# A change to a kernel

A Trainium2 kernel in Tile for eight cores. Each change is traced through the code before it is run; then its result is given, and at the end why.

## The reference

~~~python
import numpy as np
import jax
import jax.numpy as jnp
def _softmax(x, axis=-1):
    return jax.nn.softmax(x, axis=axis)
def _gelu(x):
    return jax.nn.gelu(x, approximate=True)
def _silu(x):
    return jax.nn.silu(x)
def _sigmoid(x):
    return jax.nn.sigmoid(x)
def _layernorm(x, axis=-1, eps=1e-05):
    m = jnp.mean(x, axis=axis, keepdims=True)
    v = jnp.var(x, axis=axis, keepdims=True)
    return (x - m) / jnp.sqrt(v + eps)
def _scatter_add(tgt, idx, src, axis=0):
    return tgt.at[idx].add(src)
def _segment_sum(src, seg, n):
    return jax.ops.segment_sum(src, seg, n)
kernel_name = 'mk_adaln_d1_jaxref_r4_f33fa8'
def setup_float32(seed: int=0):
    np.random.seed(seed)
    _w = jnp.asarray
    def _L0_attn_setup():
        import jax, jax.numpy as jnp
        import numpy as np
        B, T, C, H = (4, 1024, 512, 16)
        Dh = C // H
        def _feature_map(x):
            return jax.nn.elu(x) + 1.0
        key = jax.random.key(0)
        ks = jax.random.split(key, 7)
        s = 0.02
        return {'x': jax.random.normal(ks[0], (B, T, C), dtype=jnp.float32), 'cos': jax.random.uniform(ks[1], (T, Dh), dtype=jnp.float32), 'sin': jax.random.uniform(ks[2], (T, Dh), dtype=jnp.float32), 'Wq': jax.random.normal(ks[3], (C, C), dtype=jnp.float32) * s, 'Wk': jax.random.normal(ks[4], (C, C), dtype=jnp.float32) * s, 'Wv': jax.random.normal(ks[5], (C, C), dtype=jnp.float32) * s, 'Wo': jax.random.normal(ks[6], (C, C), dtype=jnp.float32) * s}
    _L0_attn_in = _L0_attn_setup()
    def _L0_ffn_setup():
        import jax, jax.numpy as jnp
        import numpy as np
        IN_F, OUT_F = (512, 512)
        N_EXPERTS, RANK, TOP_K = (8, 128, 2)
        key = jax.random.key(0)
        k_x, k_r, k_a, k_b = jax.random.split(key, 4)
        hidden_states = jax.random.normal(k_x, (4, 1024, IN_F), dtype=jnp.float32)
        router_w = jax.random.normal(k_r, (IN_F, N_EXPERTS), dtype=jnp.float32) * IN_F ** (-0.5)
        Wa = jax.random.normal(k_a, (N_EXPERTS, IN_F, RANK), dtype=jnp.float32) * IN_F ** (-0.5)
        Wb = jax.random.normal(k_b, (N_EXPERTS, RANK, OUT_F), dtype=jnp.float32) * RANK ** (-0.5)
        return {'hidden_states': hidden_states, 'router_w': router_w, 'Wa': Wa, 'Wb': Wb}
    _L0_ffn_in = _L0_ffn_setup()
    _L0_c = _w((lambda *s: np.random.randn(*s).astype(np.float32) * 0.05)(2, 512))
    _L0_wmod = _w((lambda *s: np.random.randn(*s).astype(np.float32) * 0.05)(512, 6 * 512) * 512 ** (-0.5))
    _d = {'L0_attn_x': _L0_attn_in['x'], 'L0_attn_cos': _L0_attn_in['cos'], 'L0_attn_sin': _L0_attn_in['sin'], 'L0_attn_Wq': _L0_attn_in['Wq'], 'L0_attn_Wk': _L0_attn_in['Wk'], 'L0_attn_Wv': _L0_attn_in['Wv'], 'L0_attn_Wo': _L0_attn_in['Wo'], 'L0_ffn_router_w': _L0_ffn_in['router_w'], 'L0_ffn_Wa': _L0_ffn_in['Wa'], 'L0_ffn_Wb': _L0_ffn_in['Wb'], 'L0_c': _L0_c, 'L0_wmod': _L0_wmod}
    _x0 = _d['L0_attn_x']
    _d['L0_attn_x'] = jax.random.normal(jax.random.fold_in(jax.random.key(0), 1), (2, 1024, 512), dtype=_x0.dtype)
    del _x0
    return _d
def reference_float32(L0_attn_x, L0_attn_cos, L0_attn_sin, L0_attn_Wq, L0_attn_Wk, L0_attn_Wv, L0_attn_Wo, L0_ffn_router_w, L0_ffn_Wa, L0_ffn_Wb, L0_c, L0_wmod):
    def _L0_attn_ref(x, cos, sin, Wq, Wk, Wv, Wo):
        import jax, jax.numpy as jnp
        import numpy as np
        B, T, C, H = (4, 1024, 512, 16)
        Dh = C // H
        def _feature_map(x):
            return jax.nn.elu(x) + 1.0
        b, t, c = x.shape
        h, dh = (H, c // H)
        def proj(W):
            y = jnp.einsum('btc,oc->bto', x, W)
            return y.reshape(b, t, h, dh).transpose(0, 2, 1, 3)
        q = _feature_map(proj(Wq))
        k = _feature_map(proj(Wk))
        v = proj(Wv)
        kv = jnp.einsum('bhtd,bhte->bhde', k, v)
        z = 1.0 / (jnp.einsum('bhtd,bhd->bht', q, k.sum(axis=2)) + 1e-06)
        out = jnp.einsum('bhtd,bhde,bht->bhte', q, kv, z)
        out = out.transpose(0, 2, 1, 3).reshape(b, t, c)
        return jnp.einsum('btc,oc->bto', out, Wo)
    def _L0_ffn_ref(hidden_states, router_w, Wa, Wb):
        import jax, jax.numpy as jnp
        import numpy as np
        IN_F, OUT_F = (512, 512)
        N_EXPERTS, RANK, TOP_K = (8, 128, 2)
        B, S, D = hidden_states.shape
        x = hidden_states.reshape(-1, D)
        norm = jnp.maximum(jnp.linalg.norm(x, axis=-1, keepdims=True), 1e-12)
        router_logits = x / norm @ router_w
        routing_weights = jax.nn.softmax(router_logits.astype(jnp.float32), axis=-1)
        rw, selected_experts = jax.lax.top_k(routing_weights, TOP_K)
        rw = rw / jnp.sum(rw, axis=-1, keepdims=True)
        rw = rw.astype(hidden_states.dtype)
        combine = jnp.sum(jax.nn.one_hot(selected_experts, N_EXPERTS, dtype=rw.dtype) * rw[..., None], axis=1)
        out = jnp.zeros((x.shape[0], OUT_F), dtype=hidden_states.dtype)
        for e in range(N_EXPERTS):
            out = out + combine[:, e, None] * (x @ Wa[e] @ Wb[e])
        return out.reshape(B, S, OUT_F)
    x = L0_attn_x
    mod = (_silu(L0_c) @ L0_wmod).reshape(L0_c.shape[0], 6, 1, -1)
    sa, ca, ga, sb, cb, gb = (mod[:, 0], mod[:, 1], mod[:, 2], mod[:, 3], mod[:, 4], mod[:, 5])
    ga = (2 * (ga >= 0) - 1) * jnp.maximum(jnp.abs(ga), 0.25)
    gb = (2 * (gb >= 0) - 1) * jnp.maximum(jnp.abs(gb), 0.25)
    h = _layernorm(x, axis=-1) * (1 + ca) + sa
    x = x + ga * _L0_attn_ref(h, L0_attn_cos, L0_attn_sin, L0_attn_Wq, L0_attn_Wk, L0_attn_Wv, L0_attn_Wo)
    h = _layernorm(x, axis=-1) * (1 + cb) + sb
    x = x + gb * _L0_ffn_ref(h, L0_ffn_router_w, L0_ffn_Wa, L0_ffn_Wb)
    return x
_drawn_inputs = setup_float32
def setup_float32(seed=0):
    import zlib
    import numpy as np
    out = dict(_drawn_inputs(seed))
    spreads = {}
    factors = {'L0_attn_Wq': 8.0, 'L0_attn_Wk': 8.0, 'L0_attn_Wv': 6.904, 'L0_attn_Wo': 7.57}
    for name, (base, spread) in spreads.items():
        noise = np.random.default_rng([zlib.crc32(name.encode()), seed]).standard_normal(out[name].shape)
        drawn = base * np.exp(spread * noise) if base else spread * noise
        out[name] = jnp.asarray(drawn.astype(out[name].dtype))
    for name, factor in factors.items():
        out[name] = (out[name] * factor).astype(out[name].dtype)
    return out
def setup_inputs():
    return {k: jnp.asarray(v).astype(jnp.bfloat16) for k, v in setup_float32(0).items()}
def reference(**inputs):
    out = reference_float32(**{k: v.astype(jnp.float32) for k, v in inputs.items()})
    return jax.tree.map(lambda v: v.astype(jnp.bfloat16), out)
~~~

## The kernel

This version passes the check below.

~~~python
import numpy as np
from concourse import mybir, bass
from concourse.libnrt import PhysicalAddress, get_dma_mask_from_physical, logical_to_physical_core_id
F32 = mybir.dt.float32
BF = mybir.dt.bfloat16
ALU = mybir.AluOpType
ACT = mybir.ActivationFunctionType
NE = 8
def input_shard_spec():
    return {
        "L0_attn_x": ("core_a", ("core_b", "hbm"), None),
        "L0_wmod": (None, ("core_a", "core_b", "hbm")),
    }
def _phys(arm, rank):
    base = arm.logical - arm.logical % 8
    return logical_to_physical_core_id((base + rank) % 128, arm.node_id_4, trn_type="TRN2")
def _engines(src, dst, free, n):
    ok = get_dma_mask_from_physical(src, dst) & free
    es = [e for e in range(16) if ok >> e & 1][:n]
    return sum(1 << e for e in es)
def kernel(tc, ins, outs):
    nc = tc.nc
    out = outs[0].rearrange("b t f -> (b t) f")
    pid = nc.sync.partition_id()
    from contextlib import ExitStack
    PE, DVE, AC, POOL, SP = (nc.tensor, nc.vector, nc.scalar, nc.gpsimd, nc.sync)
    with ExitStack() as st:
        sb = st.enter_context(tc.sbuf_pool(name="sb", bufs=1))
        wk = st.enter_context(tc.sbuf_pool(name="wk", bufs=2))
        pp = st.enter_context(tc.psum_pool(name="pp", bufs=6))
        px = st.enter_context(tc.psum_pool(name="px", bufs=1))
        E = mybir.EngineType
        def ps(shape, dt=F32):
            return pp.tile(shape, dt, name="ps", tag="ps")
        c2 = sb.tile([2, 512], BF, name="c2")
        xt = sb.tile([128, 2, 512], BF, name="xt")
        wm = sb.tile([128, 4, 384], BF, name="wm")
        W = {nm: sb.tile([128, 4, 512], BF, name="W" + nm) for nm in "kvqo"}
        rw = sb.tile([128, 4, 8], BF, name="rw")
        wa = [sb.tile([128, 2, 4, 128], BF, name=f"wa{i}") for i in range(4)]
        wb = [sb.tile([128, 4, 512], BF, name=f"wb{i}") for i in range(2)]
        mall = sb.tile([128, 24], F32, name="mall")
        kvall = sb.tile([128, 4, 256], BF, name="kvall")
        recv = [sb.tile([128, 7, 512], BF, name=f"recv{t}") for t in range(2)]
        x1 = [px.tile([128, 512], F32, name=f"x1{t}") for t in range(2)]
        cc = st.enter_context(tc.collective(
            replica_groups=[list(range(8))],
            shared_outs=[mall[:], kvall[:], recv[0][:], recv[1][:]], sems=4))
        s_mod, s_kv, s_o0, s_o1 = cc.sems
        st.enter_context(tc.manual_schedule(engines={E.PE, E.DVE, E.Activation, E.SP, E.Pool}))
        def load_w(nm):
            return SP.dma_start(out=W[nm][:], in_=ins["L0_attn_W" + nm].rearrange("(n p) f -> p n f", p=128))
        def after(inst, other):
            tc.add_manual_dep(inst.ins, other.ins.name, mybir.DependencyInfo(mybir.DependencyClass.Sync, mybir.DependencyReason.DATA), reason="dma order")
        SP.dma_start(out=c2[:], in_=ins["L0_c"][:, :])
        SP.dma_start(out=xt[:], in_=ins["L0_attn_x"][0].rearrange("(n p) f -> p n f", p=128))
        SP.dma_start(out=wm[:], in_=ins["L0_wmod"].rearrange("(n p) f -> p n f", p=128))
        load_w("k")
        ident = sb.tile([128, 128], BF, name="ident")
        POOL.memset(ident[:], 0.0)
        POOL.affine_select(
            out=ident[:], in_=ident[:], compare_op=ALU.not_equal, fill=1.0, base=0,
            pattern=[[-1, 128]], channel_multiplier=1)
        warm = sb.tile([128, 1], F32, name="warm")
        DVE.memset(warm[:], 0.0)
        AC.activation(warm[:], warm[:], ACT.Exp)
        ones = sb.tile([128, 1], BF, name="ones")
        DVE.memset(ones[:], 1.0)
        mhalf = sb.tile([128, 2], F32, name="mhalf")
        DVE.memset(mhalf[:], -0.5)
        epsr = sb.tile([2, 128], BF, name="epsr")
        eps_hi = 2.0 ** -20
        onesr = sb.tile([2, 128], BF, name="onesr")
        DVE.memset(onesr[:], 1.0)
        DVE.memset(epsr[:], float(1e-6 - eps_hi))
        DVE.memset(epsr[0:1, :], eps_hi)
        va = [sb.tile([128, 16, 64], BF, name=f"va{t}") for t in range(2)]
        for t in range(2):
            DVE.memset(va[t][:, :, 32:64], 1.0)
        bd = sb.tile([128, 2, 4, 128], BF, name="bd")
        POOL.memset(bd[:], 0.0)
        def warmup(n):
            for _ in range(n):
                PE.matmul(x1[1][:, 0:128], ident[:], ident[:], start=True, stop=True)
        warmup(14)
        pc = ps([128, 4, 2], BF)
        for n in range(4):
            PE.transpose(pc[:, n, :], c2[:, n * 128:(n + 1) * 128], ident[:2, :2])
        warmup(16)
        cT = sb.tile([128, 4, 2], F32, name="cT")
        DVE.tensor_copy(out=cT[:], in_=pc[:])
        th = sb.tile([128, 4, 2], F32, name="th")
        AC.activation(th[:], cT[:], ACT.Exp, scale=-1.0)
        DVE.tensor_scalar(out=th[:], in0=th[:], scalar1=1.0, scalar2=None, op0=ALU.add)
        DVE.reciprocal(out=th[:], in_=th[:])
        sT = sb.tile([128, 4, 2], BF, name="sT")
        DVE.tensor_tensor(out=sT[:], in0=th[:], in1=cT[:], op=ALU.mult)
        mv = sb.tile([128, 2, 2], F32, name="mv")
        for t in range(2):
            b6 = wk.tile([128, 6], F32, name="b6")
            DVE.bn_stats(out=b6[:], in_=xt[:, t, :])
            DVE.bn_aggr(out=mv[:, t, :], in_=b6[:])
        rs1 = sb.tile([128, 2], F32, name="rs1")
        POOL.tensor_scalar(out=rs1[:], in0=mv[:, :, 1], scalar1=1e-5, scalar2=None, op0=ALU.add)
        POOL.tensor_tensor(out=rs1[:], in0=rs1[:], in1=mhalf[:], op=ALU.pow)
        pm = ps([128, 3, 2])
        for i in range(3):
            for n in range(4):
                last = PE.matmul(pm[:, i, :], wm[:, n, i * 128:(i + 1) * 128], sT[:, n, :], start=n == 0, stop=n == 3)
                if i == 0 and n == 0:
                    after(load_w("v"), last)
        mods = sb.tile([128, 2, 4, 3], F32, name="mods")
        DVE.tensor_copy(
            out=mods[:], in_=pm[:].rearrange("p i b -> p b i").unsqueeze(2).to_broadcast([128, 2, 4, 3]))
        inc = cc.remote_dma_broadcast_einops(
            mall[:], mods[:].rearrange("p b s i -> p (b s i)"), remote_sem=s_mod, rearrange="R p (S c) -> S p (R c)")
        load_w("q")
        load_w("o")
        SP.dma_start(out=rw[:], in_=ins["L0_ffn_router_w"].rearrange("(n p) e -> p n e", p=128))
        def load_wb(i):
            return SP.dma_start(out=wb[i][:], in_=ins["L0_ffn_Wb"][4 * i:4 * i + 4].rearrange("e r o -> r e o"))
        def load_wa(i, e):
            return SP.dma_start(out=wa[i][:, e], in_=ins["L0_ffn_Wa"][2 * i + e].rearrange("(n p) r -> p n r", p=128))
        load_wb(0)
        WT = {nm: [sb.tile([128, 2, 512], BF, name=f"WT{nm}{h}") for h in range(2)] for nm in "kvqo"}
        def wtrans(nm, src, half):
            pw = ps([128, 2, 512], BF)
            for i in range(2):
                for m in range(4):
                    ncin = half * 2 + i
                    PE.transpose(pw[:, i, m * 128:(m + 1) * 128], src[m][:, ncin * 128:(ncin + 1) * 128], ident[:])
            return pw
        def wev(nm, half, pw, eng):
            if eng is DVE:
                DVE.tensor_copy(out=WT[nm][half][:], in_=pw[:])
            else:
                AC.copy(out=WT[nm][half][:], in_=pw[:])
        def rows(nm):
            return [W[nm][:, m, :] for m in range(4)]
        pt = ps([128, 4, 256], BF)
        for t in range(2):
            xn = wk.tile([128, 512], BF, name="xn")
            DVE.tensor_scalar(out=xn[:], in0=xt[:, t, :], scalar1=mv[:, t, 0:1], scalar2=rs1[:, t:t + 1], op0=ALU.subtract, op1=ALU.mult)
            for n in range(4):
                PE.transpose(pt[:, n, t * 128:(t + 1) * 128], xn[:, n * 128:(n + 1) * 128], ident[:])
        pw = wtrans("k", rows("k"), 0)
        wev("k", 0, pw, AC)
        pw = wtrans("k", rows("k"), 1)
        wev("k", 1, pw, DVE)
        cc.wait_inc(s_mod, inc, acquire=[mall[:]])
        md = sb.tile([128, 24], F32, name="md")
        DVE.tensor_scalar(out=md[:, 4:8], in0=mall[:, 4:8], scalar1=1.0, scalar2=None, op0=ALU.add)
        hT = [sb.tile([128, 256], BF, name=f"hT{n}") for n in range(4)]
        for n in (0, 2, 1, 3):
            if n < 2:
                DVE.tensor_scalar(out=hT[n][:], in0=pt[:, n, :], scalar1=md[:, 4 + n:5 + n], scalar2=mall[:, n:n + 1], op0=ALU.mult, op1=ALU.add)
            else:
                AC.activation(hT[n][:], pt[:, n, :], ACT.Identity, scale=md[:, 4 + n:5 + n], bias=mall[:, n:n + 1])
        def elu1(dst, src, shape, nm):
            e = wk.tile(shape, BF, name="e" + nm)
            AC.activation(e[:], src, ACT.Exp)
            DVE.tensor_scalar(out=e[:], in0=e[:], scalar1=1.0, scalar2=None, op0=ALU.min)
            DVE.scalar_tensor_tensor(out=dst, in0=src, scalar=1.0, in1=e[:], op0=ALU.add, op1=ALU.max)
        kk = [sb.tile([128, 512], BF, name=f"kk{t}") for t in range(2)]
        def proj(nm, t):
            p = ps([128, 512])
            for n in range(4):
                PE.matmul(p[:], hT[n][:, t * 128:(t + 1) * 128], WT[nm][n // 2][:, n % 2, :], start=n == 0, stop=n == 3)
            return p
        pk0 = proj("k", 0)
        pk1 = proj("k", 1)
        pw0 = wtrans("v", rows("v"), 0)
        pw1 = wtrans("v", rows("v"), 1)
        elu1(kk[0][:], pk0[:], [128, 512], "k")
        wev("v", 0, pw0, AC)
        wev("v", 1, pw1, DVE)
        elu1(kk[1][:], pk1[:], [128, 512], "k")
        pv0 = proj("v", 0)
        AC.copy(out=va[0][:, :, 0:32], in_=pv0[:].rearrange("p (h e) -> p h e", e=32))
        pv1 = proj("v", 1)
        AC.copy(out=va[1][:, 0:8, 0:32], in_=pv1[:, 0:256].rearrange("p (h e) -> p h e", e=32))
        DVE.tensor_copy(out=va[1][:, 8:16, 0:32], in_=pv1[:, 256:512].rearrange("p (h e) -> p h e", e=32))
        pkv = ps([128, 4, 64])
        for h in range(16):
            for t in range(2):
                hb = h % 4
                PE.matmul(pkv[32 * hb:32 * hb + 32, h // 4, :], kk[t][:, h * 32:h * 32 + 32], va[t][:, h, :],
                          start=t == 0, stop=t == 1, tile_position=(0, 32 * hb))
        kvs = sb.tile([128, 256], BF, name="kvs")
        kev = DVE.tensor_copy(out=kvs[:], in_=pkv[:].rearrange("p j e -> p (j e)"))
        for arm in tc.SwitchCoreId([E.Pool]):
            r = arm.logical % 8
            free = 0xFFFF
            transfers = []
            for s in range(4):
                dst = _phys(arm, r - r % 4 + s)
                pa = PhysicalAddress.from_phys(dst)
                m = _engines(arm.pa.phys, dst, free, 4)
                free &= ~m
                transfers.append(bass.RemoteDMATransfer(
                    dma_engine_mask=m, srcs=[kvs[:]],
                    dsts=[bass.Dst(kvall[:, r % 4, :], rid=arm.pa.rid, pnc=pa.pnc, write_sem=s_kv.sem)]))
            cc.remote_dma_fused(transfers)
        after(load_wb(1), kev)
        for i in range(4):
            for e in range(2):
                load_wa(i, e)
        DVE.tensor_scalar(out=md[:, 16:20], in0=mall[:, 16:20], scalar1=1.0, scalar2=None, op0=ALU.add)
        g2 = mall[:].rearrange("p (a s) -> p a s", a=2)[:, :, 8:12]
        sg = sb.tile([128, 2, 4], F32, name="sg")
        ab = sb.tile([128, 2, 4], F32, name="ab")
        DVE.tensor_scalar(out=sg[:], in0=g2, scalar1=0.0, scalar2=2.0, op0=ALU.is_ge, op1=ALU.mult)
        DVE.tensor_scalar(out=sg[:], in0=sg[:], scalar1=-1.0, scalar2=None, op0=ALU.add)
        DVE.scalar_tensor_tensor(out=ab[:], in0=g2, scalar=-1.0, in1=g2, op0=ALU.mult, op1=ALU.max)
        DVE.scalar_tensor_tensor(out=md[:].rearrange("p (a s) -> p a s", a=2)[:, :, 8:12], in0=ab[:], scalar=0.25, in1=sg[:], op0=ALU.max, op1=ALU.mult)
        gbb = sb.tile([128, 4], BF, name="gbb")
        DVE.tensor_copy(out=gbb[:], in_=md[:, 20:24])
        pw0 = wtrans("q", rows("q"), 0)
        wev("q", 0, pw0, AC)
        pw1 = wtrans("q", rows("q"), 1)
        wev("q", 1, pw1, DVE)
        Wog = [sb.tile([128, 512], BF, name=f"Wog{n}") for n in range(4)]
        for n in range(4):
            if n < 2:
                DVE.tensor_scalar(out=Wog[n][:], in0=W["o"][:, n, :], scalar1=md[:, 8 + n:9 + n], scalar2=None, op0=ALU.mult)
            else:
                AC.activation(Wog[n][:], W["o"][:, n, :], ACT.Copy, scale=md[:, 8 + n:9 + n])
        qT = [sb.tile([128, 2, 256], BF, name=f"qT{i}") for i in range(2)]
        for m2 in range(2):
            pq = ps([128, 2, 256])
            for i in range(2):
                m = m2 * 2 + i
                for n in range(4):
                    PE.matmul(pq[:, i, :], WT["q"][n // 2][:, n % 2, m * 128:(m + 1) * 128], hT[n][:], start=n == 0, stop=n == 3)
            elu1(qT[m2][:], pq[:], [128, 2, 256], "q")
        pw0 = wtrans("o", [w[:] for w in Wog], 0)
        wev("o", 0, pw0, AC)
        pw1 = wtrans("o", [w[:] for w in Wog], 1)
        wev("o", 1, pw1, DVE)
        pg = ps([128, 512])
        for n in range(4):
            PE.matmul(pg[:, n * 128:(n + 1) * 128], gbb[:, n:n + 1].to_broadcast([128, 128]), ident[:], start=True, stop=True)
        gbc = sb.tile([128, 512], BF, name="gbc")
        AC.copy(out=gbc[:], in_=pg[:])
        wbg = [sb.tile([128, 512], BF, name=f"wbg{e}") for e in range(8)]
        for e in (0, 1, 2, 3):
            POOL.tensor_tensor(out=wbg[e][:], in0=wb[e // 4][:, e % 4, :], in1=gbc[:], op=ALU.mult)
        for e in (4, 5, 6, 7):
            DVE.tensor_tensor(out=wbg[e][:], in0=wb[e // 4][:, e % 4, :], in1=gbc[:], op=ALU.mult)
        cc.wait_inc(s_kv, 16, acquire=[kvall[:]])
        pks = ps([128, 4, 64])
        for r in range(4):
            PE.matmul(pks[:].rearrange("p j e -> p (j e)"), ident[:], kvall[:, r, :], start=r == 0, stop=r == 3)
        for hb in range(4):
            sl = slice(32 * hb, 32 * hb + 32)
            if hb % 2 == 0:
                DVE.tensor_copy(out=bd[sl, :, :, 32 * hb:32 * hb + 32], in_=pks[sl, :, :].rearrange("p j (k e) -> p k j e", k=2))
            else:
                AC.copy(out=bd[sl, :, :, 32 * hb:32 * hb + 32], in_=pks[sl, :, :].rearrange("p j (k e) -> p k j e", k=2))
        S = [dict(), dict()]
        def attn_pe(t):
            s = S[t]
            ts = slice(t * 128, (t + 1) * 128)
            s["den"] = ps([128, 4, 128])
            s["num"] = ps([128, 4, 128])
            for j in range(4):
                PE.matmul(s["den"][:, j, :], epsr[:], onesr[:], start=True, stop=False)
                PE.matmul(s["den"][:, j, :], bd[:, 1, j, :], qT[j // 2][:, j % 2, ts], start=False, stop=True)
            for j in range(4):
                PE.matmul(s["num"][:, j, :], bd[:, 0, j, :], qT[j // 2][:, j % 2, ts], start=True, stop=True)
        def attn_dve(t):
            s = S[t]
            s["rz"] = wk.tile([128, 4, 128], F32, name="rz")
            DVE.reciprocal(out=s["rz"][:], in_=s["den"][:])
            s["attT"] = []
            for h in range(2):
                a = wk.tile([128, 2, 128], BF, name=f"attT{h}")
                DVE.tensor_tensor(out=a[:], in0=s["num"][:, 2 * h:2 * h + 2, :], in1=s["rz"][:, 2 * h:2 * h + 2, :], op=ALU.mult)
                s["attT"].append(a)
        def wo_pe(t):
            s = S[t]
            PE.matmul(x1[t][:], ident[:], xt[:, t, :], start=True, stop=False)
            for n in range(4):
                PE.matmul(x1[t][:], s["attT"][n // 2][:, n % 2, :], WT["o"][n // 2][:, n % 2, :], start=False, stop=n == 3)
        def ln2_stats(t):
            s = S[t]
            b6 = wk.tile([128, 6], F32, name="b6b")
            DVE.bn_stats(out=b6[:], in_=x1[t][:])
            s["mv"] = wk.tile([128, 2], F32, name="mvb")
            DVE.bn_aggr(out=s["mv"][:], in_=b6[:])
            s["xc"] = wk.tile([128, 512], BF, name="xc")
            AC.activation(s["xc"][:], x1[t][:], ACT.Identity, scale=-1.0, bias=s["mv"][:, 0:1])
            s["rs"] = wk.tile([128, 1], F32, name="rs2")
            POOL.tensor_scalar(out=s["rs"][:], in0=s["mv"][:, 1:2], scalar1=1e-5, scalar2=None, op0=ALU.add)
            POOL.tensor_tensor(out=s["rs"][:], in0=s["rs"][:], in1=mhalf[:, 0:1], op=ALU.pow)
        def ln2_norm(t):
            s = S[t]
            dg = wk.tile([128, 128], BF, name="dg")
            DVE.tensor_scalar(out=dg[:], in0=ident[:], scalar1=s["rs"][:], scalar2=-1.0, op0=ALU.mult, op1=ALU.mult)
            s["pt2"] = ps([128, 4, 128])
            for n in range(4):
                PE.matmul(s["pt2"][:, n, :], s["xc"][:, n * 128:(n + 1) * 128], dg[:], start=True, stop=True)
        def h2_evac(t):
            s = S[t]
            s["h2"] = [wk.tile([128, 2, 128], BF, name=f"h2{h}") for h in range(2)]
            for n in (0, 2, 1, 3):
                if n < 2:
                    DVE.tensor_scalar(out=s["h2"][0][:, n, :], in0=s["pt2"][:, n, :], scalar1=md[:, 16 + n:17 + n], scalar2=mall[:, 12 + n:13 + n], op0=ALU.mult, op1=ALU.add)
                else:
                    AC.activation(s["h2"][1][:, n - 2, :], s["pt2"][:, n, :], ACT.Identity, scale=md[:, 16 + n:17 + n], bias=mall[:, 12 + n:13 + n])
            s["sq"] = [wk.tile([128, 2, 128], BF, name=f"sq{h}") for h in range(2)]
            for h in range(2):
                DVE.tensor_tensor(out=s["sq"][h][:], in0=s["h2"][h][:], in1=s["h2"][h][:], op=ALU.mult)
        def router_pe(t):
            s = S[t]
            s["pr"] = ps([128, 16])
            for n in range(4):
                PE.matmul(s["pr"][:, 0:8], s["h2"][n // 2][:, n % 2, :], rw[:, n, :], start=n == 0, stop=n == 3)
            for n in range(4):
                PE.matmul(s["pr"][:, 8:9], s["sq"][n // 2][:, n % 2, :], ones[:], start=n == 0, stop=n == 3)
        def ha_pe(t):
            s = S[t]
            s["pha"] = []
            s["ha"] = []
            for g in range(2):
                p = ps([128, 4, 128])
                for i in range(4):
                    e = g * 4 + i
                    for n in range(4):
                        PE.matmul(p[:, i, :], wa[e // 2][:, e % 2, n, :], s["h2"][n // 2][:, n % 2, :], start=n == 0, stop=n == 3)
                s["pha"].append(p)
        def ha_evac(t, g):
            s = S[t]
            h = wk.tile([128, 4, 128], BF, name=f"ha{g}")
            AC.copy(out=h[:], in_=s["pha"][g][:])
            s["ha"].append(h)
        def router_a(t):
            s = S[t]
            s["ss"] = wk.tile([128, 1], F32, name="ss")
            DVE.tensor_scalar(out=s["ss"][:], in0=s["pr"][:, 8:9], scalar1=1e-24, scalar2=None, op0=ALU.max)
            s["rn"] = wk.tile([128, 1], F32, name="rn")
            POOL.tensor_tensor(out=s["rn"][:], in0=s["ss"][:], in1=mhalf[:, 0:1], op=ALU.pow)
            s["m8"] = wk.tile([128, 8], F32, name="m8")
            DVE.max(out=s["m8"][:], in_=s["pr"][:, 0:8])
            s["df"] = wk.tile([128, 8], F32, name="df")
            DVE.tensor_scalar(out=s["df"][:], in0=s["pr"][:, 0:8], scalar1=s["m8"][:, 0:1], scalar2=None, op0=ALU.subtract)
        def router_b(t):
            s = S[t]
            s["ex"] = wk.tile([128, 8], F32, name="ex")
            AC.activation(s["ex"][:], s["df"][:], ACT.Exp, scale=s["rn"][:])
        def router_c(t):
            s = S[t]
            wgt = wk.tile([128, 8], F32, name="wgt")
            sm = wk.tile([128, 1], F32, name="sm")
            DVE.scalar_tensor_tensor(out=wgt[:], in0=s["pr"][:, 0:8], scalar=s["m8"][:, 1:2], in1=s["ex"][:], op0=ALU.is_ge, op1=ALU.mult, accum_out=sm[:])
            rsm = wk.tile([128, 1], F32, name="rsm")
            DVE.reciprocal(out=rsm[:], in_=sm[:])
            s["comb"] = wk.tile([128, 8], BF, name="comb")
            DVE.tensor_scalar(out=s["comb"][:], in0=wgt[:], scalar1=rsm[:], scalar2=None, op0=ALU.mult)
        def comb_pe(t):
            s = S[t]
            s["pcb"] = []
            for g in range(2):
                p = ps([128, 4, 128])
                for i in range(4):
                    e = g * 4 + i
                    PE.matmul(p[:, i, :], s["comb"][:, e:e + 1].to_broadcast([128, 128]), ident[:], start=True, stop=True)
                s["pcb"].append(p)
        def gt_dve(t):
            s = S[t]
            s["gT"] = []
            for g in range(2):
                gT = wk.tile([128, 4, 128], BF, name=f"gT{g}")
                DVE.tensor_tensor(out=gT[:], in0=s["pcb"][g][:], in1=s["ha"][g][:], op=ALU.mult)
                s["gT"].append(gT)
        def wb_pe(t):
            s = S[t]
            for e in range(8):
                PE.matmul(x1[t][:], s["gT"][e // 4][:, e % 4, :], wbg[e][:], start=False, stop=e == 7, skip_group_check=True)
        o = [sb.tile([128, 512], BF, name=f"o{t}") for t in range(2)]
        def o_evac(t):
            AC.copy(out=o[t][:, 0:256], in_=x1[t][:, 0:256])
            DVE.tensor_copy(out=o[t][:, 256:512], in_=x1[t][:, 256:512])
        def send(t):
            s_o = (s_o0, s_o1)[t]
            for arm in tc.SwitchCoreId([E.Pool]):
                r = arm.logical % 8
                if r == 0:
                    cc.wait_inc(s_o, 3 * 16 + 4 * 8, acquire=[recv[t][:]])
                else:
                    dst = _phys(arm, 0)
                    m = _engines(arm.pa.phys, dst, 0xFFFF, 16)
                    cc.remote_dma(recv[t][:, r - 1, :], o[t][:], remote_sem=s_o, pid=PhysicalAddress.from_phys(dst).pnc,
                                  routing_id=arm.pa.rid, dma_engine_mask=m)
            on = out.rearrange("(r n p) f -> n p r f", n=2, p=128)[t]
            SP.dma_start(out=on[:, 0, :], in_=o[t][:], cond=pid == 0, cond_hint=True)
            SP.dma_start(out=on[:, 1:8, :], in_=recv[t][:], cond=pid == 0, cond_hint=True)
        attn_pe(0)
        attn_dve(0)
        attn_pe(1)
        attn_dve(1)
        wo_pe(0)
        ln2_stats(0)
        wo_pe(1)
        ln2_stats(1)
        ln2_norm(0)
        h2_evac(0)
        router_pe(0)
        router_a(0)
        ha_pe(0)
        ln2_norm(1)
        router_b(0)
        ha_evac(0, 0)
        router_c(0)
        ha_evac(0, 1)
        comb_pe(0)
        h2_evac(1)
        gt_dve(0)
        router_pe(1)
        wb_pe(0)
        router_a(1)
        o_evac(0)
        send(0)
        ha_pe(1)
        router_b(1)
        ha_evac(1, 0)
        router_c(1)
        ha_evac(1, 1)
        comb_pe(1)
        gt_dve(1)
        wb_pe(1)
        o_evac(1)
        send(1)
~~~

## The check

Each version is built for the chip and then run in the instruction-level simulator with its race detector on. The run must end, and the outputs must be finite and agree with the reference within bounds. A version can fail by a data race, a semaphore race, a deadlock, NaN or inf, wrong values, a read of memory that it has not written, or a refusal by the build. The simulator fills memory that was never written with NaN and refuses most reads of bytes that still belong to an earlier tile. Tile gives a tile its slot at its first write; tiles of one tag take their slots in the order in which the code first writes them, while other ready work may be reordered; a deadlock over slots is found when the kernel is built.

## Change 1, to the kernel above

~~~diff
--- before.py
+++ after.py
@@ -40,13 +40,9 @@
         wa = [sb.tile([128, 2, 4, 128], BF, name=f"wa{i}") for i in range(4)]
         wb = [sb.tile([128, 4, 512], BF, name=f"wb{i}") for i in range(2)]
         mall = sb.tile([128, 24], F32, name="mall")
-        kvall = sb.tile([128, 4, 256], BF, name="kvall")
+        kvall = sb.tile([128, 4, 132], BF, name="kvall")
         recv = [sb.tile([128, 7, 512], BF, name=f"recv{t}") for t in range(2)]
         x1 = [px.tile([128, 512], F32, name=f"x1{t}") for t in range(2)]
-        cc = st.enter_context(tc.collective(
-            replica_groups=[list(range(8))],
-            shared_outs=[mall[:], kvall[:], recv[0][:], recv[1][:]], sems=4))
-        s_mod, s_kv, s_o0, s_o1 = cc.sems
         st.enter_context(tc.manual_schedule(engines={E.PE, E.DVE, E.Activation, E.SP, E.Pool}))
         def load_w(nm):
             return SP.dma_start(out=W[nm][:], in_=ins["L0_attn_W" + nm].rearrange("(n p) f -> p n f", p=128))
@@ -55,7 +51,8 @@
         SP.dma_start(out=c2[:], in_=ins["L0_c"][:, :])
         SP.dma_start(out=xt[:], in_=ins["L0_attn_x"][0].rearrange("(n p) f -> p n f", p=128))
         SP.dma_start(out=wm[:], in_=ins["L0_wmod"].rearrange("(n p) f -> p n f", p=128))
-        load_w("k")
+        for h in range(2):
+            SP.dma_start(out=W["k"][:, 2 * h:2 * h + 2, :], in_=ins["L0_attn_Wk"].rearrange("(n p) f -> p n f", p=128)[:, 2 * h:2 * h + 2, :])
         ident = sb.tile([128, 128], BF, name="ident")
         POOL.memset(ident[:], 0.0)
         POOL.affine_select(
@@ -68,25 +65,38 @@
         DVE.memset(ones[:], 1.0)
         mhalf = sb.tile([128, 2], F32, name="mhalf")
         DVE.memset(mhalf[:], -0.5)
-        epsr = sb.tile([2, 128], BF, name="epsr")
+        epsr = sb.tile([2, 16], BF, name="epsr")
         eps_hi = 2.0 ** -20
         onesr = sb.tile([2, 128], BF, name="onesr")
         DVE.memset(onesr[:], 1.0)
         DVE.memset(epsr[:], float(1e-6 - eps_hi))
         DVE.memset(epsr[0:1, :], eps_hi)
-        va = [sb.tile([128, 16, 64], BF, name=f"va{t}") for t in range(2)]
+        va = [sb.tile([128, 16, 33], BF, name=f"va{t}") for t in range(2)]
         for t in range(2):
-            DVE.memset(va[t][:, :, 32:64], 1.0)
-        bd = sb.tile([128, 2, 4, 128], BF, name="bd")
-        POOL.memset(bd[:], 0.0)
+            DVE.memset(va[t][:, :, 32:33], 1.0)
+        hmask = sb.tile([128, 4], F32, name="hmask")
+        DVE.memset(hmask[:], 0.0)
+        for hb in range(4):
+            DVE.memset(hmask[32 * hb:32 * hb + 32, hb:hb + 1], 1.0)
+        bdn = [sb.tile([128, 2, 4, 32], BF, name=f"bdn{i}") for i in range(2)]
+        bdd = sb.tile([128, 4, 4], BF, name="bdd")
         def warmup(n):
             for _ in range(n):
                 PE.matmul(x1[1][:, 0:128], ident[:], ident[:], start=True, stop=True)
-        warmup(14)
+        def warmup2(n):
+            if n:
+                p = ps([128, 128])
+                for _ in range(n):
+                    PE.matmul(p[:], ident[:], ident[:], start=True, stop=True)
+        cc = st.enter_context(tc.collective(
+            replica_groups=[list(range(8))],
+            shared_outs=[mall[:], kvall[:], recv[0][:], recv[1][:]], sems=6))
+        s_mod, s_kv, *s_o = cc.sems
+        warmup(6)
         pc = ps([128, 4, 2], BF)
         for n in range(4):
             PE.transpose(pc[:, n, :], c2[:, n * 128:(n + 1) * 128], ident[:2, :2])
-        warmup(16)
+        warmup(20)
         cT = sb.tile([128, 4, 2], F32, name="cT")
         DVE.tensor_copy(out=cT[:], in_=pc[:])
         th = sb.tile([128, 4, 2], F32, name="th")
@@ -96,24 +106,25 @@
         sT = sb.tile([128, 4, 2], BF, name="sT")
         DVE.tensor_tensor(out=sT[:], in0=th[:], in1=cT[:], op=ALU.mult)
         mv = sb.tile([128, 2, 2], F32, name="mv")
-        for t in range(2):
+        rs1 = [sb.tile([128, 1], F32, name=f"rs1{t}") for t in range(2)]
+        def ln1_stats(t):
             b6 = wk.tile([128, 6], F32, name="b6")
             DVE.bn_stats(out=b6[:], in_=xt[:, t, :])
             DVE.bn_aggr(out=mv[:, t, :], in_=b6[:])
-        rs1 = sb.tile([128, 2], F32, name="rs1")
-        POOL.tensor_scalar(out=rs1[:], in0=mv[:, :, 1], scalar1=1e-5, scalar2=None, op0=ALU.add)
-        POOL.tensor_tensor(out=rs1[:], in0=rs1[:], in1=mhalf[:], op=ALU.pow)
+            POOL.tensor_scalar(out=rs1[t][:], in0=mv[:, t, 1:2], scalar1=1e-5, scalar2=None, op0=ALU.add)
+            POOL.tensor_tensor(out=rs1[t][:], in0=rs1[t][:], in1=mhalf[:, 0:1], op=ALU.pow)
+        ln1_stats(0)
         pm = ps([128, 3, 2])
         for i in range(3):
             for n in range(4):
-                last = PE.matmul(pm[:, i, :], wm[:, n, i * 128:(i + 1) * 128], sT[:, n, :], start=n == 0, stop=n == 3)
-                if i == 0 and n == 0:
-                    after(load_w("v"), last)
+                PE.matmul(pm[:, i, :], wm[:, n, i * 128:(i + 1) * 128], sT[:, n, :], start=n == 0, stop=n == 3)
         mods = sb.tile([128, 2, 4, 3], F32, name="mods")
-        DVE.tensor_copy(
+        mev = DVE.tensor_copy(
             out=mods[:], in_=pm[:].rearrange("p i b -> p b i").unsqueeze(2).to_broadcast([128, 2, 4, 3]))
         inc = cc.remote_dma_broadcast_einops(
             mall[:], mods[:].rearrange("p b s i -> p (b s i)"), remote_sem=s_mod, rearrange="R p (S c) -> S p (R c)")
+        ln1_stats(1)
+        after(load_w("v"), mev)
         load_w("q")
         load_w("o")
         SP.dma_start(out=rw[:], in_=ins["L0_ffn_router_w"].rearrange("(n p) e -> p n e", p=128))
@@ -137,25 +148,28 @@
                 AC.copy(out=WT[nm][half][:], in_=pw[:])
         def rows(nm):
             return [W[nm][:, m, :] for m in range(4)]
-        pt = ps([128, 4, 256], BF)
-        for t in range(2):
+        pt = [ps([128, 2, 256], BF) for _ in range(2)]
+        def ln1_norm(t):
             xn = wk.tile([128, 512], BF, name="xn")
-            DVE.tensor_scalar(out=xn[:], in0=xt[:, t, :], scalar1=mv[:, t, 0:1], scalar2=rs1[:, t:t + 1], op0=ALU.subtract, op1=ALU.mult)
-            for n in range(4):
-                PE.transpose(pt[:, n, t * 128:(t + 1) * 128], xn[:, n * 128:(n + 1) * 128], ident[:])
-        pw = wtrans("k", rows("k"), 0)
-        wev("k", 0, pw, AC)
-        pw = wtrans("k", rows("k"), 1)
-        wev("k", 1, pw, DVE)
+            DVE.tensor_scalar(out=xn[:], in0=xt[:, t, :], scalar1=mv[:, t, 0:1], scalar2=rs1[t][:], op0=ALU.subtract, op1=ALU.mult)
+            for n in range(4):
+                PE.transpose(pt[n % 2][:, n // 2, t * 128:(t + 1) * 128], xn[:, n * 128:(n + 1) * 128], ident[:])
+        warmup(10)
+        ln1_norm(0)
+        pw0 = wtrans("k", rows("k"), 0)
+        wev("k", 0, pw0, AC)
+        ln1_norm(1)
+        pw1 = wtrans("k", rows("k"), 1)
         cc.wait_inc(s_mod, inc, acquire=[mall[:]])
         md = sb.tile([128, 24], F32, name="md")
         DVE.tensor_scalar(out=md[:, 4:8], in0=mall[:, 4:8], scalar1=1.0, scalar2=None, op0=ALU.add)
         hT = [sb.tile([128, 256], BF, name=f"hT{n}") for n in range(4)]
-        for n in (0, 2, 1, 3):
-            if n < 2:
-                DVE.tensor_scalar(out=hT[n][:], in0=pt[:, n, :], scalar1=md[:, 4 + n:5 + n], scalar2=mall[:, n:n + 1], op0=ALU.mult, op1=ALU.add)
+        for n in range(4):
+            if n % 2 == 0:
+                DVE.tensor_scalar(out=hT[n][:], in0=pt[0][:, n // 2, :], scalar1=md[:, 4 + n:5 + n], scalar2=mall[:, n:n + 1], op0=ALU.mult, op1=ALU.add)
             else:
-                AC.activation(hT[n][:], pt[:, n, :], ACT.Identity, scale=md[:, 4 + n:5 + n], bias=mall[:, n:n + 1])
+                AC.activation(hT[n][:], pt[1][:, n // 2, :], ACT.Identity, scale=md[:, 4 + n:5 + n], bias=mall[:, n:n + 1])
+        wev("k", 1, pw1, DVE)
         def elu1(dst, src, shape, nm):
             e = wk.tile(shape, BF, name="e" + nm)
             AC.activation(e[:], src, ACT.Exp)
@@ -178,15 +192,14 @@
         pv0 = proj("v", 0)
         AC.copy(out=va[0][:, :, 0:32], in_=pv0[:].rearrange("p (h e) -> p h e", e=32))
         pv1 = proj("v", 1)
-        AC.copy(out=va[1][:, 0:8, 0:32], in_=pv1[:, 0:256].rearrange("p (h e) -> p h e", e=32))
-        DVE.tensor_copy(out=va[1][:, 8:16, 0:32], in_=pv1[:, 256:512].rearrange("p (h e) -> p h e", e=32))
-        pkv = ps([128, 4, 64])
-        for h in range(16):
-            for t in range(2):
+        AC.copy(out=va[1][:, :, 0:32], in_=pv1[:].rearrange("p (h e) -> p h e", e=32))
+        pkv = ps([128, 4, 33])
+        for t in range(2):
+            for h in range(16):
                 hb = h % 4
                 PE.matmul(pkv[32 * hb:32 * hb + 32, h // 4, :], kk[t][:, h * 32:h * 32 + 32], va[t][:, h, :],
-                          start=t == 0, stop=t == 1, tile_position=(0, 32 * hb))
-        kvs = sb.tile([128, 256], BF, name="kvs")
+                          start=t == 0 and h < 4, stop=t == 1, tile_position=(0, 32 * hb), skip_group_check=True)
+        kvs = sb.tile([128, 132], BF, name="kvs")
         kev = DVE.tensor_copy(out=kvs[:], in_=pkv[:].rearrange("p j e -> p (j e)"))
         for arm in tc.SwitchCoreId([E.Pool]):
             r = arm.logical % 8
@@ -248,34 +261,47 @@
         for e in (4, 5, 6, 7):
             DVE.tensor_tensor(out=wbg[e][:], in0=wb[e // 4][:, e % 4, :], in1=gbc[:], op=ALU.mult)
         cc.wait_inc(s_kv, 16, acquire=[kvall[:]])
-        pks = ps([128, 4, 64])
+        pks = ps([128, 4, 33])
         for r in range(4):
             PE.matmul(pks[:].rearrange("p j e -> p (j e)"), ident[:], kvall[:, r, :], start=r == 0, stop=r == 3)
-        for hb in range(4):
-            sl = slice(32 * hb, 32 * hb + 32)
-            if hb % 2 == 0:
-                DVE.tensor_copy(out=bd[sl, :, :, 32 * hb:32 * hb + 32], in_=pks[sl, :, :].rearrange("p j (k e) -> p k j e", k=2))
-            else:
-                AC.copy(out=bd[sl, :, :, 32 * hb:32 * hb + 32], in_=pks[sl, :, :].rearrange("p j (k e) -> p k j e", k=2))
+        DVE.tensor_tensor(out=bdd[:], in0=pks[:, :, 32:33].to_broadcast([128, 4, 4]),
+                          in1=hmask[:].unsqueeze(1).to_broadcast([128, 4, 4]), op=ALU.mult)
+        for i in range(2):
+            DVE.tensor_tensor(out=bdn[i][:], in0=pks[:, 2 * i:2 * i + 2, 0:32].unsqueeze(2).to_broadcast([128, 2, 4, 32]),
+                              in1=hmask[:].unsqueeze(1).unsqueeze(3).to_broadcast([128, 2, 4, 32]), op=ALU.mult)
         S = [dict(), dict()]
         def attn_pe(t):
             s = S[t]
             ts = slice(t * 128, (t + 1) * 128)
-            s["den"] = ps([128, 4, 128])
-            s["num"] = ps([128, 4, 128])
+            s["den"] = ps([128, 16])
+            s["num"] = ps([128, 4, 4, 32])
             for j in range(4):
-                PE.matmul(s["den"][:, j, :], epsr[:], onesr[:], start=True, stop=False)
-                PE.matmul(s["den"][:, j, :], bd[:, 1, j, :], qT[j // 2][:, j % 2, ts], start=False, stop=True)
+                PE.matmul(s["den"][:, 4 * j:4 * j + 4], onesr[:], epsr[:, 0:4], start=True, stop=False)
+                PE.matmul(s["den"][:, 4 * j:4 * j + 4], qT[j // 2][:, j % 2, ts], bdd[:, j, :], start=False, stop=True)
             for j in range(4):
-                PE.matmul(s["num"][:, j, :], bd[:, 0, j, :], qT[j // 2][:, j % 2, ts], start=True, stop=True)
+                PE.matmul(s["num"][:, j, :, :].rearrange("p a b -> p (a b)"), qT[j // 2][:, j % 2, ts], bdn[j // 2][:, j % 2, :, :].rearrange("p a b -> p (a b)"), start=True, stop=True)
         def attn_dve(t):
             s = S[t]
-            s["rz"] = wk.tile([128, 4, 128], F32, name="rz")
-            DVE.reciprocal(out=s["rz"][:], in_=s["den"][:])
+            rz = wk.tile([128, 16], F32, name="rz")
+            DVE.reciprocal(out=rz[:], in_=s["den"][:])
+            s["att"] = []
+            for h in range(2):
+                a = wk.tile([128, 2, 128], BF, name=f"att{h}")
+                DVE.tensor_tensor(out=a[:].rearrange("p j (a b) -> p j a b", b=32), in0=s["num"][:, 2 * h:2 * h + 2, :, :],
+                                  in1=rz[:, 8 * h:8 * h + 8].rearrange("p (j a) -> p j a", a=4).unsqueeze(3).to_broadcast([128, 2, 4, 32]), op=ALU.mult)
+                s["att"].append(a)
+        def attn_tr(t):
+            s = S[t]
             s["attT"] = []
             for h in range(2):
+                p = ps([128, 2, 128], BF)
+                for i in range(2):
+                    PE.transpose(p[:, i, :], s["att"][h][:, i, :], ident[:])
                 a = wk.tile([128, 2, 128], BF, name=f"attT{h}")
-                DVE.tensor_tensor(out=a[:], in0=s["num"][:, 2 * h:2 * h + 2, :], in1=s["rz"][:, 2 * h:2 * h + 2, :], op=ALU.mult)
+                if h == 0:
+                    AC.copy(out=a[:], in_=p[:])
+                else:
+                    DVE.tensor_copy(out=a[:], in_=p[:])
                 s["attT"].append(a)
         def wo_pe(t):
             s = S[t]
@@ -297,17 +323,17 @@
             s = S[t]
             dg = wk.tile([128, 128], BF, name="dg")
             DVE.tensor_scalar(out=dg[:], in0=ident[:], scalar1=s["rs"][:], scalar2=-1.0, op0=ALU.mult, op1=ALU.mult)
-            s["pt2"] = ps([128, 4, 128])
-            for n in range(4):
-                PE.matmul(s["pt2"][:, n, :], s["xc"][:, n * 128:(n + 1) * 128], dg[:], start=True, stop=True)
+            s["pt2"] = [ps([128, 2, 128]) for _ in range(2)]
+            for n in range(4):
+                PE.matmul(s["pt2"][n // 2][:, n % 2, :], s["xc"][:, n * 128:(n + 1) * 128], dg[:], start=True, stop=True)
         def h2_evac(t):
             s = S[t]
             s["h2"] = [wk.tile([128, 2, 128], BF, name=f"h2{h}") for h in range(2)]
             for n in (0, 2, 1, 3):
                 if n < 2:
-                    DVE.tensor_scalar(out=s["h2"][0][:, n, :], in0=s["pt2"][:, n, :], scalar1=md[:, 16 + n:17 + n], scalar2=mall[:, 12 + n:13 + n], op0=ALU.mult, op1=ALU.add)
+                    DVE.tensor_scalar(out=s["h2"][0][:, n, :], in0=s["pt2"][0][:, n, :], scalar1=md[:, 16 + n:17 + n], scalar2=mall[:, 12 + n:13 + n], op0=ALU.mult, op1=ALU.add)
                 else:
-                    AC.activation(s["h2"][1][:, n - 2, :], s["pt2"][:, n, :], ACT.Identity, scale=md[:, 16 + n:17 + n], bias=mall[:, 12 + n:13 + n])
+                    AC.activation(s["h2"][1][:, n - 2, :], s["pt2"][1][:, n - 2, :], ACT.Identity, scale=md[:, 16 + n:17 + n], bias=mall[:, 12 + n:13 + n])
             s["sq"] = [wk.tile([128, 2, 128], BF, name=f"sq{h}") for h in range(2)]
             for h in range(2):
                 DVE.tensor_tensor(out=s["sq"][h][:], in0=s["h2"][h][:], in1=s["h2"][h][:], op=ALU.mult)
@@ -379,28 +405,31 @@
                 PE.matmul(x1[t][:], s["gT"][e // 4][:, e % 4, :], wbg[e][:], start=False, stop=e == 7, skip_group_check=True)
         o = [sb.tile([128, 512], BF, name=f"o{t}") for t in range(2)]
         def o_evac(t):
-            AC.copy(out=o[t][:, 0:256], in_=x1[t][:, 0:256])
-            DVE.tensor_copy(out=o[t][:, 256:512], in_=x1[t][:, 256:512])
+            AC.copy(out=o[t][:], in_=x1[t][:])
         def send(t):
-            s_o = (s_o0, s_o1)[t]
+            near, far = s_o[2 * t:2 * t + 2]
             for arm in tc.SwitchCoreId([E.Pool]):
                 r = arm.logical % 8
                 if r == 0:
-                    cc.wait_inc(s_o, 3 * 16 + 4 * 8, acquire=[recv[t][:]])
+                    cc.wait_inc(near, 3 * 16, acquire=[recv[t][:, 0:3, :]])
+                    cc.wait_inc(far, 4 * 8, acquire=[recv[t][:, 3:7, :]])
                 else:
                     dst = _phys(arm, 0)
                     m = _engines(arm.pa.phys, dst, 0xFFFF, 16)
-                    cc.remote_dma(recv[t][:, r - 1, :], o[t][:], remote_sem=s_o, pid=PhysicalAddress.from_phys(dst).pnc,
+                    cc.remote_dma(recv[t][:, r - 1, :], o[t][:], remote_sem=near if r < 4 else far, pid=PhysicalAddress.from_phys(dst).pnc,
                                   routing_id=arm.pa.rid, dma_engine_mask=m)
             on = out.rearrange("(r n p) f -> n p r f", n=2, p=128)[t]
             SP.dma_start(out=on[:, 0, :], in_=o[t][:], cond=pid == 0, cond_hint=True)
-            SP.dma_start(out=on[:, 1:8, :], in_=recv[t][:], cond=pid == 0, cond_hint=True)
+            SP.dma_start(out=on[:, 1:4, :], in_=recv[t][:, 0:3, :], cond=pid == 0, cond_hint=True)
+            SP.dma_start(out=on[:, 4:8, :], in_=recv[t][:, 3:7, :], cond=pid == 0, cond_hint=True)
         attn_pe(0)
         attn_dve(0)
+        attn_tr(0)
         attn_pe(1)
         attn_dve(1)
         wo_pe(0)
         ln2_stats(0)
+        attn_tr(1)
         wo_pe(1)
         ln2_stats(1)
         ln2_norm(0)
~~~

### Trace

1. Hunks in order.
- `kvall` shrinks to `[128, 4, 132]`, and the collective moves below the constants with `sems=6`.
- `W["k"]` loads in two halves.
- `epsr` becomes `[2, 16]` and `va` gets 33 columns. `bd` gives way to `hmask`, `bdn` and `bdd`. `warmup2` is defined.
- LN1 statistics split per `t`, and `rs1` becomes a list. The `v` load now waits on `mev`.
- `pt` becomes two `ps` tiles, and `wev("k", 1)` moves after `hT`.
- `pkv` becomes `[128, 4, 33]` with `t` outer and fewer starts.
- `pks` is masked by `hmask`. Attention becomes token-major, with `attn_tr` transposing back.
- `pt2` splits in two, `o_evac` uses one engine, and `send` uses two semaphores per tile.

2. Names and first writers.
- `s_mod, s_kv, *s_o = cc.sems` takes 2 + 4. `near, far = s_o[2 * t:2 * t + 2]` gives indices 0,1 then 2,3. `send` no longer assigns `s_o`, so the closure is read.
- `hmask` is zeroed, then set on partitions 0, 32, 64 and 96, all quadrant starts.
- `epsr[:, 0:4]` and `onesr` are fully written. `va[t][:, :, 32:33]` is set to 1.0, and the copies fill 0:32 of all 16 heads.
- `mhalf[:, 0:1]` still exists. `warmup2` is never called.

3. Does the moved collective leave a use before its creation? The first use is `cc.remote_dma_broadcast_einops`, below it. The printed lines do not show what its entry and exit emit inside the manual schedule; no fault can be read from that.

4. Pool, DVE and SP order in the opening.
- DVE runs `sT`, `ln1_stats(0)`, the `mods` copy, then `ln1_stats(1)`. Pool runs the `rs1[0]` pair, the broadcast, then the `rs1[1]` pair.
- The broadcast needs `mods`, which needs `pm`, `wm` and `sT`; none needs `rs1[1]`.
- `ln1_norm(1)` needs `rs1[1]`, which waits for local issue of the broadcast. `cc.wait_inc(s_mod, inc, ...)` comes later.
- SP holds the `v` load until `mev`, whose inputs `c2` and `wm` were queued earlier. No cycle.

5. Could the first PSUM tiles block? In first-write order: `pc`, `pm`, `pt[0]`, `pt[1]`, `pw0`, `pw1`, exactly six. `pk0` and `pk1` take the slots of `pc` and `pm`, read long before. The two `v` transposes come after those of `pt` are released by `hT`, whose inputs precede them on PE. `pv0` and `pv1` follow `wev("k", 0)` and `wev("k", 1)`, both ahead of the `v` evacuations on their engines. The order closes.

6. `pt` layout. n = 0,1,2,3 writes `pt[0][:,0]`, `pt[1][:,0]`, `pt[0][:,1]`, `pt[1][:,1]`. The reads use `n // 2` with the same parity. DVE reads only bank `pt[0]` and ScalarE only `pt[1]`. Transposes overwrite, so the t=1 writes leave t=0 columns alone.

7. `pkv` with `start=t == 0 and h < 4`. Would h=4 add onto stale data?
- h=0 writes quadrant 0, columns 0:33, with start. The Trainium skill's PSUM page says this clears the bits of the whole bank on that quadrant only. h=1,2,3 do so for quadrants 1, 2 and 3.
- h=4 (quadrant 0, columns 33:66) finds bits clear and overwrites. h=15 writes quadrant 3, columns 99:132, the same way.
- At t=1, h=0 has no start and its bit is set, so it adds. h=15 is the last.
- No later start falls in the bank, and matmuls complete in program order. All matmuls use row position 0, so distinct row tiles do not meet in a bank. The group is right.

8. `kvs` and `kvall` sizes. 4 × 33 = 132, matching `kvall[:, r % 4, :]` and the `pks` view. Each core receives four transfers on four engines each, and the wait is still 16.

9. Masking. `bdd` takes `[128,4,1]` from PSUM and `hmask` as `[128,1,4]` from SBUF, so there is one PSUM input. `bdn[i]` has free dims 2 × 4 × 32, three dims, which the three 3-D patterns of tensor-tensor hold. Partition p of quadrant hb survives only in column hb, so head 4j+hb gets its own key sum and kv block.

10. `attn_pe`. For j=0, `onesr` against `epsr[:, 0:4]` gives `[128, 4]`, each about 1e-6, since the two rows sum to it. Then `qT` against `bdd[:, 0, :]` adds. For j=1 the start clears all bits of the bank, but j=0 is complete and its data stays. j=3 ends at column 16. `num` is 4 × 128 fp32, one bank.

11. `attn_dve` and `attn_tr`. `rz[:, 8 * h:8 * h + 8]` as (j a) aligns with j = 2h, 2h+1 and heads a. `att[h][:, i, :]` is tokens by the 128 channels of j = 2h+i; its transpose is what `wo_pe` reads as `attT[n // 2][:, n % 2, :]`. The h=0 bank is read by ScalarE, the h=1 bank by DVE.

12. Do engines cross in the tail? PE: den0/num0, tr0, den1/num1, `wo_pe(0)`, tr1, `wo_pe(1)`. DVE: `attn_dve(0)`, tr0 copy, `attn_dve(1)`, `ln2_stats(0)`, tr1 copy. ScalarE: tr0 copy, `xc(0)`, tr1 copy. Each waits for an earlier PE item, and `att(1)` precedes `ln2_stats(0)` on DVE.

13. Slots with split `pt2`, counted strictly in rotation: pt2_00, pt2_01, pr0, pha00, pha01, pt2_10, pt2_11, pcb00, pcb01, pr1, pha10, pha11, pcb10, pcb11.
- pt2_11 needs pt2_00, freed by `h2_evac(0)`. pcb01 needs pr0, freed by `router_c(0)`, which `comb_pe(0)` awaits anyway.
- pr1 and pha10 need the two `ha_evac(0, ...)`. pha11 and pcb10 need `h2_evac(1)`, which `router_pe(1)` already awaits. pcb11 needs `gt_dve(0)`.
- Every release sits earlier on its engine. No slot cycle.
- The `wk` tags `att`, `rz` and `attT` each have two tiles for two buffers.

14. `send`. r=1..3 write `recv[:, 0:3]` on `near`, 3 × 16 = 48. r=4..7 write `recv[:, 3:7]` on `far`, 4 × 8 = 32, the same terms as the old sum. The output DMAs split at 1:4 and 4:8, matching the acquired slices. No increment can satisfy the other wait.

15. Weighing. No printed line gives a race, wrong index, unwritten read or illegal operand. The riskiest new access is the startless `pkv` write for h ≥ 4; `start=t == 0 and h < 4` with `h` running upward closes it. The residual doubt is the collective created inside the manual schedule. The forecast is a pass.

Verdict before the run: it passes the check (chance of passing: 86 in 100).

### Result

The version passed the check.

## Why change 1 passed

A near version gave wrong values:

~~~text
AssertionError: relative error 9.058777e-02 > 2e-2
assert 0.09058776960469407 < 0.02
~~~

From that version to this one:

~~~diff
--- before.py
+++ after.py
@@ -199,5 +199,5 @@
                 hb = h % 4
                 PE.matmul(pkv[32 * hb:32 * hb + 32, h // 4, :], kk[t][:, h * 32:h * 32 + 32], va[t][:, h, :],
-                          start=t == 0, stop=True, tile_position=(0, 32 * hb), skip_group_check=True)
+                          start=t == 0 and h < 4, stop=t == 1, tile_position=(0, 32 * hb), skip_group_check=True)
         kvs = sb.tile([128, 132], BF, name="kvs")
         kev = DVE.tensor_copy(out=kvs[:], in_=pkv[:].rearrange("p j e -> p (j e)"))
~~~

The easiest place to break is the new `pkv` loop. With `for t in range(2):` outside `for h in range(16):`, four accumulation groups are open at once in each quadrant of one bank, for example h=0, 4, 8 and 12 in quadrant 0. The deciding rule is the PSUM page's: a start clears the written-bits of the whole 2 KiB bank on the quadrants written, and a later matmul without start overwrites where a bit is clear.

`start=t == 0 and h < 4` gives each quadrant exactly one start, from h=0 to 3. Heads 4 to 15 find clear bits and overwrite their own 33 columns; at t=1 every bit is set, so all 16 heads add.

The near version's `start=t == 0` let h=4, 8 and 12 clear the bits of earlier heads in the quadrant. At t=1 heads 0 to 11 then overwrote their t=0 sums, and only 12 to 15 kept both token tiles. That fits the finite `relative error 9.058777e-02 > 2e-2`. The other difference, `stop=True` against `stop=t == 1`, likely plays no part: the same page measures no effect of the last flag on the chip.

The earlier kernel also started every head, but ran t inside h, so each group was finished before the next start. The chip itself was not run.

The trace in hindsight. Step 7 decided it: it walked h=0 to 4 and 15 at t=0 and h=0 at t=1, and found one start per quadrant, which is the very point on which the near version fails. Two statements are false, without effect. Step 2 has `hmask` "set on partitions 0, 32, 64 and 96", but each memset covers the 32 partitions from there, as step 9 assumes. The other is step 3's "The first use is `cc.remote_dma_broadcast_einops`"; `s_mod, s_kv, *s_o = cc.sems` uses `cc` earlier, directly after its creation. The other counts hold on recounting: 4 × 33 = 132, six first PSUM tiles for six buffers, 3 × 16 = 48 and 4 × 8 = 32. Step 3 rested on the unprinted entry and exit of the collective inside the manual schedule; the pass settles that doubt for the build and the simulator only.

To carry over. When a loop is reordered so that several accumulation groups stay open in one PSUM bank and quadrant, check that only the first matmul issued there carries start, or that the region is memset to 0 first and none carries it, and that the groups use disjoint columns.
